# A change to a kernel

A Trainium2 kernel in raw Bass. Each change is traced through the code before it is run; then its result is given, and at the end why.

## The inputs

From the reference program:

~~~python
kernel_name = 'mk_decoder_postln_d2_seqx_r4_7dc2b3'
~~~

The reference program's inputs, by name, type and shape:

~~~text
x: float32 [8, 256, 512]
ctx_1024: float32 [8, 256, 256]
mask_BxS2_bf1: bool [8, 256]
L0_attn_wq: float32 [512, 512]
L0_attn_wk: float32 [512, 512]
L0_attn_wv: float32 [512, 512]
L0_attn_wo: float32 [512, 512]
L0_xattn_Wq: float32 [512, 512]
L0_xattn_bq: float32 [512]
L0_xattn_Wk: float32 [256, 512]
L0_xattn_bk: float32 [512]
L0_xattn_Wv: float32 [256, 512]
L0_xattn_bv: float32 [512]
L0_xattn_Wkv_dca: float32 [256, 1024]
L0_xattn_bkv_dca: float32 [1024]
L0_xattn_qn_w: float32 [32]
L0_xattn_qn_b: float32 [32]
L0_xattn_kn_w: float32 [32]
L0_xattn_kn_b: float32 [32]
L0_xattn_kn_dca_w: float32 [32]
L0_xattn_kn_dca_b: float32 [32]
L0_xattn_Wo: float32 [512, 512]
L0_xattn_bo: float32 [512]
L0_ffn_W_g: float32 [2048, 512]
L0_ffn_W_u: float32 [2048, 512]
L0_ffn_W_d: float32 [512, 2048]
L1_attn_Wq: float32 [512, 2048]
L1_attn_bq: float32 [2048]
L1_attn_Wk: float32 [512, 128]
L1_attn_bk: float32 [128]
L1_attn_Wv: float32 [512, 128]
L1_attn_bv: float32 [128]
L1_attn_Wo: float32 [2048, 512]
L1_attn_bo: float32 [512]
L1_xattn_Wq: float32 [512, 2048]
L1_xattn_Wk: float32 [256, 1024]
L1_xattn_Wv: float32 [256, 1024]
L1_xattn_Wo: float32 [2048, 512]
L1_ffn_w_fc: float32 [2048, 512]
L1_ffn_w_proj: float32 [512, 2048]
~~~

## The kernel

This version passes the check below. Parts that the changes do not touch are left out, as marked.

~~~python
from contextlib import ExitStack
import numpy as np
import concourse.bass as bass
from concourse import mybir
F32 = mybir.dt.float32
F32R = mybir.dt.float32r
BF16 = mybir.dt.bfloat16
I32 = mybir.dt.int32
U8 = mybir.dt.uint8
ALU = mybir.AluOpType
ACT = mybir.ActivationFunctionType
AX = mybir.AxisListType
RED = bass.bass_isa.ReduceOp
P = 128
B, S, D = 8, 256, 512
KD = D // P
QT = S // P
C = 256
KC = C // P
# ... lines 20 to 23 left out
class Batch:
    def __init__(self, c, i=None, pairs=0):
        self.c, self.i, self.pairs = c, i, pairs
    def plus(self, d):
        return Batch(self.c + d, self.i, self.pairs)
    @property
    def parity(self):
        return self.c % 2
    @property
    def turn(self):
        return self.c // B
    @property
    def members(self):
        return [self.c + 2 * k for k in range(self.pairs)] if self.i is not None else [self.c]
    def affine(self, values, waited=True):
        if self.i is None or len(values) == 1:
            return values[0]
        slope = values[-1] - values[-2]
        base = max(v - slope * k for k, v in enumerate(values))
        assert base > 0 or not waited, values
        return base + self.i * slope if slope else base
    def columns(self, scale, shift, size):
        at = (scale * (self.c % B) + shift) * size
        if self.i is None:
            return slice(at, at + size)
# ... lines 49 to 59 stand in the diff
        self.place = {r: {} for r in rings}
        self.before = {r: {} for r in rings}
        self.buffer = {r: {} for r in rings}
        total = {e: 0 for e in events}
        for b, jobs in self.slots:
            local = {r: 0 for r in rings}
            number = {r: sum(job[0] in kinds for job in jobs) for r, (_, kinds) in rings.items()}
            for job in jobs:
                key = (job[0], b + job[1], *job[2:])
                for e, weight in events.items():
                    w = weight.get(job[0], 0)
                    w = w(key[1] // B) if callable(w) else w
# ... lines 72 to 86 left out
    def done(self, event, batch, kind, *args):
        got = [self.count[event].get((kind, m, *args)) for m in batch.members]
        if all(g is None for g in got):
            return None
        assert None not in got, (event, kind, args, got)
        return batch.affine(got)
# ... lines 93 to 98 left out
    def freed(self, ring, event, batch, kind, *args, of=None):
        keys = [self.before[ring][(kind, m, *args)] for m in batch.members]
        if keys[0] is None and batch.i is None:
            return None
        if of is not None:
            keys = [None if k is None else of(k) for k in keys]
        got = [0 if k is None else self.count[event][k] for k in keys]
        value = batch.affine(got)
        return None if isinstance(value, int) and value == 0 else value
    def walk(self, eng, do):
# ... lines 109 to 120 stand in the diff
        for job in self.epilogue:
            do(job, Batch(B * len(self.firsts) - 1 + job[1]))
def nonzero(value):
    return not isinstance(value, int) or value > 0
def passes(hi_lo_a, hi_lo_b):
    (ah, al), (bh, bl) = hi_lo_a, hi_lo_b
    return [(ah, bh), (ah, bl), (al, bh)]
def split_high(eng, out, in_, scale=1.0):
    return eng.activation(out, in_, ACT.Copy, scale=scale)
def split_low(eng, out, in_, high, scale=1.0):
    if scale == 1.0:
        return eng.tensor_tensor(out, in_, high.bitcast(F32), ALU.subtract)
    return eng.scalar_tensor_tensor(out, in_, scale, high.bitcast(F32), ALU.mult, ALU.subtract)
def inverse_root_column(eng, linked, n, half, root, tmp):
    eng.tensor_scalar(root.bitcast(I32), half.bitcast(I32), -0.5, RSQRT_SEED, ALU.mult, ALU.add).then_inc(linked, 1)
    for step in range(3):
        eng.wait_ge(linked, n + 2 * step + 1)
        eng.tensor_scalar(tmp, root, root, half, ALU.mult, ALU.mult).then_inc(linked, 1)
# ... lines 139 to 142 left out
def norm_statistics(eng, linked, n, y, st, eps):
# ... lines 144 to 148 left out
    eng.tensor_scalar(st[:, 8:9], st[:, 7:8], eps, 0.5, ALU.add, ALU.mult).then_inc(linked, 1)
    eng.wait_ge(linked, n + 3)
    return eng.tensor_scalar(st[:, 9:10].bitcast(I32), st[:, 8:9].bitcast(I32), -0.5, POSITIVE_SEED, ALU.mult, ALU.add)
def newton_root(eng, rooting, n, half, root, tmp, three_halves):
    for step in range(3):
        if step:
            eng.wait_ge(rooting, n + 4 * step)
        eng.tensor_tensor(tmp, root, half, ALU.mult).then_inc(rooting, 1)
        eng.wait_ge(rooting, n + 4 * step + 1)
        eng.tensor_tensor(tmp, tmp, root, ALU.mult).then_inc(rooting, 1)
        eng.wait_ge(rooting, n + 4 * step + 2)
        eng.tensor_tensor(tmp, three_halves, tmp, ALU.subtract).then_inc(rooting, 1)
        eng.wait_ge(rooting, n + 4 * step + 3)
        ins = eng.tensor_tensor(root, root, tmp, ALU.mult)
        if step < 2:
            ins.then_inc(rooting, 1)
# ... lines 165 to 168 left out
def norm_apply(eng, y, out, st):
    return eng.tensor_scalar(out, y, st[:, 6:7], st[:, 9:10], ALU.subtract, ALU.mult)
def add_head(eng, out, probs, values):
    for kt, (high, low) in enumerate(probs):
# ... lines 173 to 180 left out
def step_lists(number, lags, batch_jobs, front):
# ... lines 182 to 192 left out
    def slot(prev, nxt):
        return [job for s in range(number) for job in step(s, prev, nxt)]
    tail = [job for s in range(number, max(batch_jobs) + 1) for job in step(s, False, False)]
    prologue = [(k[0], 0, *k[1:]) for s in sorted(front) for k in front[s]]
    return prologue, slot(False, True), slot(True, True), slot(True, False), tail
def prepare_transposed(nc, g, name, w, sources, behind):
    loaded = [g.sem(f"{name}_w{n}_loaded") for n in range(len(sources))]
    turned, high, low = g.sem(name + "_w_turned"), g.sem(name + "_w_high"), g.sem(name + "_w_low")
    tiles = [(n, it) for n in range(len(sources)) for it in range(KD)]
    with nc.sbuf_tensor(name + "_raw", [P, len(sources), KD, D], F32) as raw, nc.Block() as block:
        @block.sync
        def _(eng):
            for n, src in enumerate(sources):
                eng.dma_start(raw[:, n, :, :], src.rearrange("(o p) i -> p o i", p=P)).then_inc(loaded[n], 16)
# ... lines 207 to 209 left out
        def _(eng):
            for k, (n, it) in enumerate(tiles):
                if it == 0:
                    eng.wait_ge(loaded[n], 16)
# ... lines 214 to 218 left out
                ins.then_inc(turned, 1)
        @block.scalar
        def _(eng):
            for k, (n, it) in enumerate(tiles):
                eng.wait_ge(turned, k + 1)
                split_high(eng, w[n][0][:, it, :], g.R[:, k % g.NR, :]).then_inc(high, 1)
# ... lines 225 to 229 left out
def self_attention_0(nc, g, x, wq, wk, wv, wo):
    H, HD = 16, 32
# ... lines 232 to 235 left out
    NS = 4 * NU
# ... lines 237 to 239 left out
    front = {0: [("xload",)], 3: [("xt", 0)], 4: [("xt", 1)], 5: [("q", 0)], 8: [("q", 1)], 9: [("k", 0)], 10: [("k", 1)],
             12: [("v", 0)], 13: [("v", 1)]}
    prologue, first, middle, last, tail = step_lists(NS, lags, tile_jobs, front)
    ring = ("xt", "q", "k", "v", "pt", "at", "out")
    halves = ("xt", "q", "k", "v", "pt", "at")
    plan = Plan(
        prologue, first, middle, last, tail,
        events={"full": dict.fromkeys(ring, 1), "high": dict.fromkeys(halves, 1), "low": dict.fromkeys(ring, 1),
                "score": {"score": 1}, "max": {"max": 1}, "exp": {"exp": 1}, "av": {"av": 1},
                "norm": {"norm": 1}, "copied": {"xload": 1}, "stats": {"out": 1}, "rooting": {"out": POOL_ROOT_STEPS},
                "root": {"out": 1}, "link": {"norm": 3, "out": STATISTICS_STEPS, "fin": 1}},
        rings={"R": (g.NR, ring), "P": (NP, {"exp": lambda u, r: 4 * u + r}), "T": (NT, {"pt": lambda u, r: 4 * u + r}), "S": (3, {"score": score_bank})})
    with ExitStack() as mem:
        def sb(name, shape, dt=F32):
            return mem.enter_context(nc.sbuf_tensor("a0_" + name, shape, dt))
        def pair(name, shape):
            return sb(name + "_hi", shape, F32R), sb(name + "_lo", shape, F32R)
        w_q, w_k, w_v, w_o = w = [pair(n, [P, KD, D]) for n in ("wq", "wk", "wv", "wo")]
# ... lines 258 to 263 left out
        xT = pair("xT", [P, KD, S])
# ... lines 265 to 274 left out
        st = sb("st", [P, 12])
        rden = sb("rden", [P, H])
        full, high, low = g.sem("a0_bank_full"), g.sem("a0_high_split"), g.sem("a0_bank_done")
        scored, maxed, exped = g.sem("a0_scores_ready"), g.sem("a0_max_ready"), g.sem("a0_probs_ready")
        added, normed = g.sem("a0_heads_added"), g.sem("a0_heads_ready")
        copied, linked = g.sem("a0_x_copied"), g.sem("a0_link")
        gathered, rooting, rooted = g.sem("a0_variance_ready"), g.sem("a0_root_steps"), g.sem("a0_root_ready")
        block = mem.enter_context(nc.Block())
        @block.tensor
        def _(eng):
            def do(job, b):
# ... lines 286 to 342 left out
                if kind == "av":
# ... lines 344 to 347 left out
                    if gr == 0 and r == 0:
                        eng.wait_ge(low, plan.done("low", b, "v", 1))
                        prev = plan.done("norm", b, "norm", 0) if qt else plan.done("norm", b.plus(-1), "norm", 1)
# ... lines 351 to 471 left out
def sum_products(eng, out, steps, start=True, stop=True):
# ... lines 473 to 475 left out
def prepare_natural(nc, g, name, loads, centred, splits, prefetched=None, behind=((), ())):
    ready, high, low = [g.sem(f"{name}_w_{n}") for n in ("centred", "high", "low")]
    loaded = prefetched or g.sem(name + "_w_loaded")
# ... lines 479 to 516 left out
def cross_attention_0(nc, g, ctx, a):
    H, HD, NDCA = 16, 32, 16
# ... lines 519 to 525 left out
    NS = 4 * NU
# ... lines 527 to 533 left out
    front = {0: [("load",), ("copy", 0), ("yt",)], 2: [("k", 0)], 3: [("xt", 0), ("copy", 1)], 4: [("kn", 0)], 5: [("k", 1)],
             6: [("kt", 0)], 7: [("kn", 1), ("xt", 1)], 8: [("kt", 1)], 10: [("q", 0)], 11: [("q", 1)], 12: [("qn", 0)],
             13: [("qt", 0), ("qn", 1)], 14: [("v", 0)], 15: [("v", 1)]}
    prologue, first, middle, last, tail = step_lists(NS, lags, batch_jobs, front)
# ... lines 538 to 540 left out
    plan = Plan(
        prologue, first, middle, last, tail,
        events={"full": dict.fromkeys(ring, 1), "high": dict.fromkeys(halves, 1), "low": dict.fromkeys(ring, 1),
                "score": {"score": 1}, "max": {"max": 1}, "exp": {"exp": 1}, "av": {"av": 1},
                "norm": {"norm": 1}, "copied": {"copy": 1}, "loaded": {"load": 16},
                "square": {"q": 1, "k": 1}, "normal": {"qn": 1, "kn": 1}, "affine": {"qt": 1, "kt": 1},
# ... lines 547 to 550 left out
    with ExitStack() as mem:
        def sb(name, shape, dt=F32):
            return mem.enter_context(nc.sbuf_tensor("x0_" + name, shape, dt))
        def pair(name, shape):
            return sb(name + "_hi", shape, F32R), sb(name + "_lo", shape, F32R)
        w_q, w_o = pair("wq", [P, KD, D]), pair("wo", [P, KD, D])
        w_k, w_v, w_dk, w_dv = (pair(n, [P, KC, D]) for n in ("wk", "wv", "wdk", "wdv"))
# ... lines 558 to 564 left out
        yT = pair("yT", [P, KC, S])
        ydT = pair("ydT", [P, KC, P])
        with ExitStack() as raws:
# ... lines 568 to 602 left out
            filled, scaled, stacked = g.sem("x0_constants"), g.sem("x0_norms_scaled"), g.sem("x0_bias_stacked")
# ... lines 604 to 631 left out
        xT = pair("xT", [P, KD, S])
# ... lines 633 to 646 left out
        st = [sb(f"st{t}", [P, 12]) for t in range(QT)]
        rden = sb("rden", [P, H])
        full, high, low = g.sem("x0_bank_full"), g.sem("x0_high_split"), g.sem("x0_bank_done")
        scored, maxed, exped = g.sem("x0_scores_ready"), g.sem("x0_max_ready"), g.sem("x0_probs_ready")
        added, normed = g.sem("x0_heads_added"), g.sem("x0_heads_ready")
        copied, loaded, linked = g.sem("x0_x_copied"), g.sem("x0_ctx_loaded"), g.sem("x0_link")
        squared, affined = g.sem("x0_squares_ready"), g.sem("x0_affine_ready")
        gathered, rooting, rooted = g.sem("x0_variance_ready"), g.sem("x0_root_steps"), g.sem("x0_root_ready")
# ... lines 655 to 673 left out
        def _(eng):
            def do(job, b):
# ... lines 676 to 684 left out
                if kind in ("q", "k"):
                    eng.wait_ge(gathered, plan.done("stats", b, kind, *a))
                    half, root, tmp = (hst[kind + str(a[0])][:, n, :] for n in range(3))
# ... lines 688 to 704 left out
        def _(eng):
            def do(job, b):
# ... lines 707 to 762 left out
                if kind == "av":
# ... lines 764 to 766 left out
                    if gr == 0 and r == 0:
                        eng.wait_ge(low, plan.done("low", b, "v", 1))
                        prev = plan.done("norm", b, "norm", 0) if qt else plan.done("norm", b.plus(-1), "norm", 1)
# ... lines 770 to 807 left out
        def _(eng):
            def do(job, b):
                kind, a = job[0], job[2:]
                if kind in ("qt", "kt"):
# ... lines 812 to 818 left out
                    for lo_c, hi_c, wb, n in cols:
                        ins = eng.activation(dst[:, :, lo_c:hi_c], src[:, :, lo_c:hi_c], ACT.Identity,
                                             scale=wb[:, n:n + 1], bias=wb[:, n + 1:n + 2])
# ... lines 822 to 858 left out
        def _(eng):
            def do(job, b):
# ... lines 861 to 866 left out
                if kind in ("q", "k"):
                    eng.wait_ge(squared, plan.done("square", b, kind, *a))
                    n = plan.start("link", b, 1, kind, *a)
                    half, root = (hst[kind + str(a[0])][:, n, :] for n in range(2))
# ... lines 871 to 932 left out
def prepare_signs(nc, g, w_gate, w_up, w_down, gateT, upT, downT):
    NBUF = 3
    HT = 4 * KD
    chunks = [(w, c) for w in range(3) for c in range(4)]
    loaded = [g.sem(f"f0_w_loaded{i}") for i in range(NBUF)]
    positive, signed = g.sem("f0_w_positive"), g.sem("f0_w_signed")
    turned, copied = g.sem("f0_w_turned"), g.sem("f0_w_copied")
# ... lines 940 to 995 left out
def ternary_ffn_0(nc, g, w_gate, w_up, w_down, prefetch):
    HT = 4 * KD
    LAG = 3
    NP = 4
    def slot(prev, nxt):
        jobs = []
        for m in range(HT):
            jobs.append(("up", 0, m))
            if m:
                jobs.append(("hid", 0, m - 1))
            if m >= LAG:
                jobs.append(("down", 0, m - LAG))
            if prev and m in (1, 2):
                jobs.append(("fin", -1, m - 1))
            if prev and m in (4, 5):
                jobs.append(("apply", -1, m - 4))
            if nxt and m in (6, 7):
                jobs.append(("ln", 1, m - 6))
            if nxt and m in (9, 11):
                jobs.append(("round", 1, (m - 9) // 2))
            if nxt and m in (12, 14):
                jobs.append(("qt", 1, (m - 12) // 2))
        jobs.append(("hid", 0, HT - 1))
        return jobs + [("down", 0, m) for m in range(HT - LAG, HT)]
# ... lines 1020 to 1022 left out
    plan = Plan(
        [("ln", 0, 0), ("ln", 0, 1), ("round", 0, 0), ("round", 0, 1), ("qt", 0, 0), ("qt", 0, 1)],
        slot(False, True), slot(True, True), slot(True, False),
        [("fin", 0, 0), ("fin", 0, 1), ("apply", 0, 0), ("apply", 0, 1)],
        events={"full": dict.fromkeys(ring, 1), "free": dict.fromkeys(frees, 1), "quant": {"round": 1},
                "turned": {"qt": 1}, "z": {"up": 1}, "silu": {"up": 1}, "high": {"hid": 1}, "low": {"hid": 1},
# ... lines 1029 to 1035 left out
    with ExitStack() as mem:
        def sb(name, shape, dt=F32):
            return mem.enter_context(nc.sbuf_tensor("f0_" + name, shape, dt))
# ... lines 1039 to 1054 left out
        st = {n: [sb(f"st_{n}{t}", [P, 12]) for t in range(QT)] for n in ("ln", "fin")}
        full, free, quantised = g.sem("f0_bank_full"), g.sem("f0_bank_free"), g.sem("f0_x_rounded")
        turned, zed, silued = g.sem("f0_x_turned"), g.sem("f0_gate_scaled"), g.sem("f0_gate_ready")
        high, low, downed = g.sem("f0_high_split"), g.sem("f0_low_split"), g.sem("f0_down_added")
        summed, linked, filled = g.sem("f0_sum_ready"), g.sem("f0_link"), g.sem("f0_ones_filled")
        gathered, rooting, rooted = g.sem("f0_variance_ready"), g.sem("f0_root_steps"), g.sem("f0_root_ready")
# ... lines 1061 to 1209 left out
        self.loads, self.loaded = loads, g.sem(name + "_w_loaded")
# ... lines 1211 to 1221 left out
def self_attention_1(nc, g, w, prefetch):
    NHEADS, HD = 16, 128
    SCALE = 1.0 / HD
    def slot(prev, nxt):
        p, n = (lambda *j: [j] if prev else []), (lambda *j: [j] if nxt else [])
        return (n("load", 1) + [("score", 0), ("max", 0)] + n("xt", 1, 0) + p("av", -1) + n("xt", 1, 1) + [("exp", 0)]
                + p("out", -1, 0) + n("kq", 1) + p("out", -1, 1) + [("scale", 0)] + n("v", 1) + p("fin", -1, 0)
                + [("pt", 0)] + p("fin", -1, 1))
    ring = ("xt", "kq", "v", "pt", "av", "out")
    halves = ("xt", "kq", "v", "pt", "av")
    plan = Plan(
        [("load", 0), ("xt", 0, 0), ("xt", 0, 1), ("kq", 0), ("v", 0)], slot(False, True), slot(True, True),
        slot(True, False), [("av", 0), ("out", 0, 0), ("out", 0, 1), ("fin", 0, 0), ("fin", 0, 1)],
        events={"full": dict.fromkeys(ring, 1), "high": dict.fromkeys(halves, 1), "low": dict.fromkeys(ring, 1),
                "score": {"score": 1}, "max": {"max": 1}, "exp": {"exp": 1}, "scaled": {"scale": 1},
                "copied": {"load": 1}, "link": {"max": 1, "scale": 1, "out": STATISTICS_STEPS, "fin": 1},
                "stats": {"out": 1}, "rooting": {"out": POOL_ROOT_STEPS}, "root": {"out": 1}},
        rings={"R": (4, ring)})
    with ExitStack() as mem:
        def sb(name, shape, dt=F32):
            return mem.enter_context(nc.sbuf_tensor("a1_" + name, shape, dt))
        def pair(name, shape):
            return sb(name + "_hi", shape, F32R), sb(name + "_lo", shape, F32R)
        w_k, w_v, w_o = pair("wk", [P, KD, HD]), pair("wv", [P, KD, HD]), pair("wo", [P, D])
# ... lines 1246 to 1264 left out
        xT = pair("xT", [P, KD, S])
# ... lines 1266 to 1272 left out
        st = [sb(f"st{t}", [P, 12]) for t in range(QT)]
        full, high, low = g.sem("a1_bank_full"), g.sem("a1_high_split"), g.sem("a1_bank_done")
        scored, maxed, exped = g.sem("a1_scores_ready"), g.sem("a1_max_ready"), g.sem("a1_exp_ready")
        scaled, copied, linked = g.sem("a1_probs_ready"), g.sem("a1_x_copied"), g.sem("a1_link")
        gathered, rooting, rooted = g.sem("a1_variance_ready"), g.sem("a1_root_steps"), g.sem("a1_root_ready")
# ... lines 1278 to 1291 left out
        def _(eng):
            def do(job, b):
# ... lines 1294 to 1337 left out
                if kind == "out":
                    eng.wait_ge(low, plan.done("low", b, "av"))
# ... lines 1340 to 1355 left out
        def _(eng):
            def do(job, b):
                kind, a = job[0], job[2:]
                if kind == "load":
                    if (count := plan.done("full", b.plus(-2), "xt", 1)) is not None:
                        eng.wait_ge(full, count)
                    eng.activation(xs[b.parity][:, :, :].rearrange("p t d -> p (t d)"),
                                   g.x[:, b.columns(1, 0, QT * D)], ACT.Copy).then_inc(copied, 1)
                if kind in halves:
# ... lines 1365 to 1370 left out
                    ins.then_inc(high, 1)
                if kind == "exp":
                    eng.wait_ge(maxed, plan.done("max", b, "max"))
# ... lines 1374 to 1376 left out
                    ins.then_inc(exped, 1)
            plan.walk(eng, do)
        @block.vector
        def _(eng):
            def do(job, b):
                kind, a = job[0], job[2:]
                if kind in halves:
                    eng.wait_ge(high, plan.done("high", b, kind, *a))
# ... lines 1385 to 1390 left out
                if kind == "max":
                    eng.wait_ge(scored, plan.done("score", b, "score"))
# ... lines 1393 to 1396 left out
                    eng.tensor_scalar(nmax[:, :], nmax[:, :], SCALE, None, ALU.mult).then_inc(maxed, 1)
                if kind == "scale":
                    eng.wait_ge(exped, plan.done("exp", b, "exp"))
# ... lines 1400 to 1405 left out
                    ins.then_inc(scaled, 1)
                if kind == "out":
# ... lines 1408 to 1411 left out
                    eng.tensor_tensor(x_tile, g.R[:, plan.buf("R", b, "out", t), :], x_tile, ALU.add).then_inc(low, 1)
                    eng.wait_ge(low, plan.done("low", b, "out", t))
                    eng.tensor_copy(st[t][:, 11:12], g.three_halves[:, :])
                    norm_statistics(eng, linked, n, x_tile, st[t], 1e-5).then_inc(gathered, 1)
                if kind == "fin":
                    t, = a
                    x_tile = g.x[:, b.columns(QT, t, D)]
                    eng.wait_ge(rooted, plan.done("root", b, "out", t))
                    norm_apply(eng, x_tile, x_tile, st[t]).then_inc(linked, 1)
            plan.walk(eng, do)
class RawProjections(Prefetch):
    def __init__(self, nc, g, mem, wq, wk, wv, wo, heads=4, kv_heads=2):
        super().__init__(g, "x1", [])
        self.sources, self.q_width, self.kv_width = (wq, wk, wv, wo), heads * P, kv_heads * P
        self.q, self.o, self.k, self.v = (mem.enter_context(nc.sbuf_tensor("x1_raw_" + n, shape, F32)) for n, shape in (
            ("q", [P, KD, heads * P]), ("o", [P, heads, D]), ("k", [P, KC, kv_heads * P]), ("v", [P, KC, kv_heads * P])))
        self.loads = self.of_turn(0)
    def of_turn(self, turn):
        wq, wk, wv, wo = self.sources
        qcols = slice(turn * self.q_width, (turn + 1) * self.q_width)
        kcols = slice(turn * self.kv_width, (turn + 1) * self.kv_width)
        tiles = "(k p) n -> p k n"
        return [(self.q[:, :, :], wq[:, qcols].rearrange(tiles, p=P)), (self.k[:, :, :], wk[:, kcols].rearrange(tiles, p=P)),
                (self.v[:, :, :], wv[:, kcols].rearrange(tiles, p=P)), (self.o[:, :, :], wo[qcols, :].rearrange(tiles, p=P))]
def cross_attention_1(nc, g, ctx, mask, raw):
# ... lines 1437 to 1447 stand in the diff
            + p("av", -1, 1) + n("v", 1)
            + [("score", 0, 1, 1), ("max", 0, 0, 1), ("exp", 0, 0, 1)] + p("out", -1, 0) + [("pt", 0, 0)]
# ... lines 1450 to 1466 stand in the diff
                    "whigh": {"qkv": 1, "o": 1}, "wlow": {"qkv": 1, "o": 1}, "qkvloaded": {"qkv": 48}, "oloaded": {"o": 16}},
            rings={"R": (4, ring), "T": (NT, {"pt": lambda h: h})}, turns=NPASS)
    with ExitStack() as mem:
        def sb(name, shape, dt=F32):
# ... lines 1471 to 1477 stand in the diff
        with nc.sbuf_tensor("x1_mask8", [P, B * S], U8) as mask8, nc.Block() as block:
            loaded8, made, cleared = g.sem("x1_mask_loaded"), g.sem("x1_mask_made"), g.sem("x1_row_made")
            @block.sync
            def _(eng):
                eng.dma_start(mask8[:, :], mask.rearrange("b s -> (b s)").partition_broadcast(P)).then_inc(loaded8, 16)
            @block.vector
            def _(eng):
                eng.wait_ge(loaded8, 16)
                eng.tensor_scalar(masked[:, :], mask8[:, :], 1.0, -NEG, ALU.subtract, ALU.mult).then_inc(made, 1)
                eng.tensor_reduce(some[:, :], mask8[:, :].rearrange("p (b s) -> p b s", b=B), AX.X,
                                  ALU.max).then_inc(made, 1)
            @block.gpsimd
            def _(eng):
                eng.memset(first_row[:, :], 0.0).then_inc(cleared, 1)
                eng.wait_ge(cleared, 1)
                eng.memset(first_row[0:1, :], 1.0).then_inc(cleared, 1)
# ... lines 1494 to 1500 stand in the diff
        probs = [[sb(f"probs{t}{r}", [P, 2, S]) for r in range(2)] for t in range(QT)]
        probsT = [pair(f"probsT{i}", [P, QT, S]) for i in range(NT)]
        oT = pair("oT", [P, NH, S])
        nmax = sb("nmax", [P, QT, 2, 2])
# ... lines 1505 to 1512 stand in the diff
        def tensor_job(eng, job, b):
            kind, a = job[0], job[2:]
            if kind in ring:
                bank = g.R[:, plan.buf("R", b, kind, *a), :]
                if (count := plan.freed("R", "low", b, kind, *a)) is not None:
                    eng.wait_ge(low, count)
            if kind == "xt":
                eng.wait_ge(copied, plan.done("copied", b, "load"))
                for kt in range(KD):
                    ins = eng.transpose(bank[:, kt * P:(kt + 1) * P], xs[b.parity][:, a[0], kt * P:(kt + 1) * P], g.ident[:, :])
                ins.then_inc(full, 1)
            if kind == "yt":
                eng.wait_ge(loaded, plan.done("loaded", b, "load"))
                for k in range(KC):
                    for t in range(QT):
                        ins = eng.transpose(bank[:, k * S + t * P:k * S + (t + 1) * P], ys[:, t, k * P:(k + 1) * P],
# ... lines 1529 to 1551 stand in the diff
                t, r = a
                eng.wait_ge(low, plan.done("low", b, "q", r))
                if (count := plan.done("exp", b.plus(-1), "exp", t, r)) is not None:
                    eng.wait_ge(exped, count)
                for j in range(2):
                    out = g.S[:, 2 * t + r, j * S:(j + 1) * S]
                    eng.matmul(out, first_row[:, :], masked[:, b.columns(1, 0, S)], start=True, stop=False)
                    steps = [(qh[:, 2 * r + j, t * P:(t + 1) * P], kh[:, r, :])
                             for qh, kh in passes(qT[b.parity], kT[b.parity])]
                    ins = sum_products(eng, out, steps, start=False)
                ins.then_inc(scored, 1)
            if kind == "pt":
                h, = a
                eng.wait_ge(scaled, plan.done("scaled", b, "scale", QT - 1, h // 2))
# ... lines 1566 to 1570 left out
            if kind == "av":
                r, = a
                eng.wait_ge(low, plan.done("low", b, "pt", 2 * r + 1))
                for j in range(2):
                    pT = probsT[plan.buf("T", b, "pt", 2 * r + j)]
                    steps = [(vh[:, kt, r * HD:(r + 1) * HD], ph[:, kt, :]) for kt in range(QT)
                             for vh, ph in passes(V[b.parity], pT)]
                    ins = sum_products(eng, bank[:, j * S:(j + 1) * S], steps)
                ins.then_inc(full, 1)
            if kind == "out":
                t, = a
                if b.turn:
                    eng.wait_ge(w_low, plan.done("wlow", Batch(B * b.turn), "o"))
                eng.wait_ge(low, plan.done("low", b, "av", 1))
                steps = [(oh[:, h, t * P:(t + 1) * P], wh[:, h, :]) for h in range(NH) for oh, wh in passes(oT, w_o)]
                sum_products(eng, bank, steps).then_inc(full, 1)
        def parts(kind, b, a):
# ... lines 1588 to 1596 stand in the diff
                return half, *(t[:, :, :] for t in (kT if kind == "k" else V)[b.parity])
            if kind == "av":
                return half, *(t[:, 2 * a[0]:2 * a[0] + 2, :] for t in oT)
            return half, *(t[:, :, :] for t in probsT[plan.buf("T", b, "pt", *a)])
        def scalar_job(eng, job, b):
            kind, a = job[0], job[2:]
            if kind in ("qkv", "o"):
                eng.wait_ge(full, plan.done("full", b.plus(-1), *(("q", 1) if kind == "qkv" else ("out", 1))))
                if kind == "qkv":
                    eng.wait_ge(full, plan.done("full", b.plus(-1), "v"))
                    eng.wait_ge(w_qkv_loaded, plan.done("qkvloaded", b, "qkv"))
                else:
                    eng.wait_ge(w_o_loaded, plan.done("oloaded", b, "o"))
                for src, hi, _ in weight_splits(kind):
                    ins = split_high(eng, hi, src)
# ... lines 1612 to 1617 stand in the diff
                t, r = a
                eng.wait_ge(maxed, plan.done("max", b, "max", t, r))
                for j in range(2):
                    ins = eng.activation(probs[t][r][:, j, :], g.S[:, 2 * t + r, j * S:(j + 1) * S], ACT.Exp,
                                         bias=nmax[:, t, r, j:j + 1], accum_out=total[:, t, r, j:j + 1])
                ins.then_inc(exped, 1)
        def vector_job(eng, job, b):
            kind, a = job[0], job[2:]
            if kind in ("qkv", "o"):
# ... lines 1627 to 1630 left out
            if kind in halves:
                src, hi, lo = parts(kind, b, a)
                eng.wait_ge(high, plan.done("high", b, kind, *a))
                split_low(eng, lo, src, hi, SCALE if kind == "q" else 1.0).then_inc(low, 1)
            if kind == "max":
                t, r = a
                eng.wait_ge(scored, plan.done("score", b, "score", t, r))
                eng.tensor_reduce(nmax[:, t, r, :], g.S[:, 2 * t + r, :].rearrange("p (j k) -> p j k", j=2), AX.X,
                                  ALU.max, negate=True).then_inc(maxed, 1)
            if kind == "scale":
                t, r = a
                eng.wait_ge(exped, plan.done("exp", b, "exp", t, r))
                n = plan.start("link", b, 1, "scale", t, r)
                if nonzero(n):
                    eng.wait_ge(linked, n)
                eng.reciprocal(total[:, t, r, :], total[:, t, r, :]).then_inc(linked, 1)
                eng.wait_ge(linked, n + 1)
                eng.tensor_scalar(total[:, t, r, :], total[:, t, r, :], some[:, b.columns(1, 0, 1)], None,
                                  ALU.mult).then_inc(rtotalled, 1)
            if kind == "out":
# ... lines 1651 to 1659 stand in the diff
                        eng.wait_ge(linked, n)
                    eng.tensor_tensor(sums, bank, sums, ALU.add).then_inc(low, 1)
                    eng.wait_ge(low, plan.done("low", b, "out", t))
                    eng.tensor_copy(st[t][:, 11:12], g.three_halves[:, :])
                    norm_statistics(eng, linked, n, sums, st[t], 1e-5).then_inc(gathered, 1)
# ... lines 1665 to 1674 stand in the diff
                                g.x[:, b.columns(1, 0, QT * D)]).then_inc(copied, 1)
            if kind == "out" and b.turn == final:
                t, = a
                eng.wait_ge(gathered, plan.done("stats", b, "out", t))
                norm_root(eng, rooting, plan.start("rooting", b, POOL_ROOT_STEPS, "out", t, waited=False), st[t],
                          g.three_halves[:, :]).then_inc(rooted, 1)
            if kind == "scale":
                t, r = a
                eng.wait_ge(rtotalled, plan.done("rtotal", b, "scale", t, r))
                eng.tensor_tensor(probs[t][r][:, :, :], probs[t][r][:, :, :],
                                  total[:, t, r, :].unsqueeze(2).to_broadcast([P, 2, S]), ALU.mult).then_inc(scaled, 1)
        def sync_job(eng, job, b):
            if job[0] in ("qkv", "o") and b.turn < final:
                eng.wait_ge(w_low, plan.done("wlow", b, job[0]))
# ... lines 1689 to 1699 stand in the diff
        prepare_natural(nc, g, "x1", raw.loads, [], weight_splits("qkv") + weight_splits("o"), prefetched=raw.loaded)
        block = mem.enter_context(nc.Block())
        @block.tensor
        def _(eng):
# ... lines 1704 to 1722 left out
def round_e4m3(eng, linked, n, lifted, value, tmp, out):
    eng.tensor_scalar(lifted.bitcast(I32), lifted.bitcast(I32), EXPONENT, HALF_BIT, ALU.bitwise_and, ALU.bitwise_or).then_inc(linked, 1)
    eng.wait_ge(linked, n + 1)
    eng.scalar_tensor_tensor(tmp, lifted, LEAST, value, ALU.max, ALU.add).then_inc(linked, 1)
    eng.wait_ge(linked, n + 2)
    return eng.scalar_tensor_tensor(out, lifted, LEAST, tmp, ALU.max, ALU.subtract, reverse1=True)
def fp8_ffn_1(nc, g, w_fc, w_proj, out):
    HT = 4 * KD
# ... lines 1731 to 1734 left out
    def slot(prev, nxt):
        jobs = []
        for m in range(HT // 2):
            jobs.append(("up", 0, m))
            if prev and m in (1, 3):
                jobs.append(("fin", -1, m // 2))
            if prev and m in (4, 6):
                jobs.append(("apply", -1, m // 2 - 2))
            if m >= LAG:
                jobs.append(("down", 0, m - LAG))
        return jobs + [("down", 0, m) for m in range(HT // 2 - LAG, HT // 2)]
    plan = Plan(
        [], slot(False, True), slot(True, True), slot(True, False), [("fin", 0, 0), ("fin", 0, 1), ("apply", 0, 0), ("apply", 0, 1)],
        events={"full": {"up": 1}, "relu": {"up": 1}, "square": {"up": 1}, "round": {"up": 1}, "down": {"down": 1},
                "sum": {"fin": 1}, "link": {"up": 2, "fin": STATISTICS_STEPS, "apply": 1},
                "stats": {"fin": 1}, "rooting": {"fin": POOL_ROOT_STEPS}, "root": {"fin": 1}},
        rings={"R": (4, ("up",)), "H": (NP, ("up",)), "Z": (2, ("up",))})
    with ExitStack() as mem:
        def sb(name, shape, dt=F32):
            return mem.enter_context(nc.sbuf_tensor("f1_" + name, shape, dt))
        xT, fcT = sb("xT", [P, KD, B * S], BF16), sb("fcT", [P, KD, HT * P], BF16)
        projT = sb("projT", [P, HT, D], BF16)
        amax = sb("amax", [P, 4])
        scale, inverse = sb("scale", [P, 4]), sb("inverse", [P, 4])
        lifted = sb("lift", [P, 4])
        scaled = sb("scaled", [P, 4])
        chunks = [(w, c) for w in (X, FC, PROJ) for c in range(4)]
        with ExitStack() as raws:
# ... lines 1763 to 1765 left out
            tmp = raws.enter_context(nc.sbuf_tensor("f1_w_tmp", [P, W], F32))
            rounded = [raws.enter_context(nc.sbuf_tensor(f"f1_w_rounded{i}", [P, W], BF16)) for i in range(2)]
            loaded = [g.sem(f"f1_w_loaded{i}") for i in range(2)]
            maxed, reduced, ready = g.sem("f1_amax_ready"), g.sem("f1_amax_reduced"), g.sem("f1_scales_ready")
            lifted_s, rounded_s, linked = g.sem("f1_w_scaled"), g.sem("f1_w_rounded"), g.sem("f1_w_link")
            turned, copied = g.sem("f1_w_turned"), g.sem("f1_w_copied")
            with nc.Block() as block:
# ... lines 1773 to 1775 left out
                def _(eng):
                    eng.dma_start(raw[0][:, :, :].rearrange("p c (j d) -> p (c j) d", j=4),
                                  w_fc.rearrange("(j p) d -> p j d", p=P)).then_inc(loaded[0], 16)
                    eng.dma_start(raw[1][:, :, :], w_proj.rearrange("(c p) h -> p c h", p=P)).then_inc(loaded[1], 16)
                @block.vector
                def _(eng):
                    chain = 0
                    for w in (X, FC, PROJ):
                        if w != X:
                            eng.wait_ge(loaded[w - FC], 16)
                        src = g.x[:, :] if w == X else raw[w - FC][:, :, :].rearrange("p c n -> p (c n)")
                        eng.tensor_reduce(amax[:, w:w + 1], src, AX.X, ALU.max, apply_absolute_value=True).then_inc(maxed, 1)
# ... lines 1788 to 1791 left out
                        eng.reciprocal(inverse[:, w:w + 1], scale[:, w:w + 1]).then_inc(linked, 1)
# ... lines 1793 to 1795 left out
                        for n in [n for n, (v, _) in enumerate(chunks) if v == w]:
                            eng.wait_ge(lifted_s, n + 1)
                            if n >= 2:
                                eng.wait_ge(turned, 2 * (n - 1))
# ... lines 1800 to 1810 left out
                def _(eng):
                    def scale_chunk(n):
# ... lines 1813 to 1817 left out
                        eng.activation(lift[n % 2][:, :], source(w, c), ACT.Copy,
                                       scale=lifted[:, w:w + 1]).then_inc(lifted_s, 1)
# ... lines 1820 to 1908 left out
        st = [sb(f"st{t}", [P, 12]) for t in range(QT)]
        full, relued, squared = g.sem("f1_bank_full"), g.sem("f1_relu_ready"), g.sem("f1_square_ready")
        rounded, downed, summed, linked = g.sem("f1_hidden_ready"), g.sem("f1_down_added"), g.sem("f1_sum_ready"), g.sem("f1_link")
        stored = g.sem("out_stored")
        gathered, rooting, rooted = g.sem("f1_variance_ready"), g.sem("f1_root_steps"), g.sem("f1_root_ready")
# ... lines 1914 to 1939 left out
        def _(eng):
            def do(job, b):
                if job[0] == "up":
# ... lines 1943 to 1945 left out
                    eng.activation(relu[z][:, :], g.R[:, plan.buf("R", b, "up", m), :], ACT.Relu,
                                   scale=scaled[:, 2:3]).then_inc(relued, 1)
# ... lines 1948 to 2008 left out
        self.S = banks[:, 4:8, :]
# ... lines 2010 to 2015 left out
    def sb(self, name, shape, dt=F32):
        return self.mem.enter_context(self.nc.sbuf_tensor(name, shape, dt))
# ... lines 2018 to 2078 left out
~~~

## The check

Each version is built for the chip and then run in the instruction-level simulator with its race detector on. The run must end, and the outputs must be finite and agree with the reference within bounds. A version can fail by a data race, a semaphore race, a deadlock, NaN or inf, wrong values, a read of memory that it has not written, or a refusal by the build. The simulator fills memory that was never written with NaN and refuses most reads of bytes that still belong to an earlier tile.

## Change 1, to the kernel above

~~~diff
--- before.py
+++ after.py
@@ -49,11 +49,11 @@
         return bass.ds(self.i * (2 * scale * size) + at, size)
 class Plan:
     def __init__(self, prologue, first, middle, last, epilogue, events, rings, turns=1):
-        self.firsts, self.lasts = (first, last) if turns > 1 else ([first], [last])
-        self.prologue, self.middle, self.epilogue = prologue, middle, epilogue
+        self.firsts, self.middles, self.lasts = (first, middle, last) if turns > 1 else ([first], [middle], [last])
+        self.prologue, self.epilogue = prologue, epilogue
         self.slots = [(0, prologue)]
         for turn in range(turns):
-            self.slots += [(B * turn, self.firsts[turn])] + [(B * turn + b, middle) for b in range(1, B - 1)]
+            self.slots += [(B * turn, self.firsts[turn])] + [(B * turn + b, self.middles[turn]) for b in range(1, B - 1)]
             self.slots += [(B * turn + B - 1, self.lasts[turn])]
         self.slots += [(B * turns - 1, epilogue)]
         self.count = {e: {} for e in events}
@@ -109,12 +109,12 @@
         for job in self.prologue:
             do(job, Batch(job[1]))
         pairs = (B - 2) // 2
-        for turn, (first, last) in enumerate(zip(self.firsts, self.lasts)):
+        for turn, (first, middle, last) in enumerate(zip(self.firsts, self.middles, self.lasts)):
             for job in first:
                 do(job, Batch(B * turn + job[1]))
             with eng.Fori(0, pairs) as i:
                 for c in (1, 2):
-                    for job in self.middle:
+                    for job in middle:
                         do(job, Batch(B * turn + c, i, pairs).plus(job[1]))
             for job in last:
                 do(job, Batch(B * turn + B - 1 + job[1]))
@@ -1437,11 +1437,11 @@
     NPASS, NH, NKV, HD = 4, 4, 2, 128
     SCALE = float(1.0 / np.float32(np.sqrt(HD)))
     NT = 2
-    def slot(prev, nxt, qkv=False, o=False):
-        p, n = (lambda *j: [j] if prev else []), (lambda *j: [j] if nxt else [])
+    def slot(prev, nxt, fresh, qkv=False, o=False):
+        p, n, f = (lambda *j: [j] if prev else []), (lambda *j: [j] if nxt else []), (lambda *j: [j] if fresh else [])
         return (
-            n("load", 1) + [("score", 0, 0, 0)] + ([("qkv", 1)] if qkv else []) + p("max", -1, 1, 1) + n("yt", 1) + p("exp", -1, 1, 1) + p("av", -1, 0)
-            + n("k", 1) + p("scale", -1, 1, 1) + n("xt", 1, 0) + n("xt", 1, 1)
+            n("load", 1) + [("score", 0, 0, 0)] + ([("qkv", 1)] if qkv else []) + p("max", -1, 1, 1) + f("yt", 1) + p("exp", -1, 1, 1) + p("av", -1, 0)
+            + n("k", 1) + p("scale", -1, 1, 1) + f("xt", 1, 0) + f("xt", 1, 1) + f("park", 1)
             + [("score", 0, 1, 0), ("max", 0, 0, 0), ("exp", 0, 0, 0)] + n("q", 1, 0) + [("scale", 0, 0, 0)]
             + p("pt", -1, 2) + p("pt", -1, 3)
             + [("score", 0, 0, 1), ("max", 0, 1, 0), ("exp", 0, 1, 0)] + n("q", 1, 1) + [("scale", 0, 1, 0)]
@@ -1450,17 +1450,19 @@
             + [("scale", 0, 0, 1)] + p("out", -1, 1) + [("pt", 0, 1)] + p("fin", -1, 0) + p("fin", -1, 1) + ([("o", 0)] if o else []))
     ring = ("xt", "yt", "q", "k", "v", "pt", "av", "out")
     halves = ("xt", "yt", "q", "k", "v", "pt", "av")
-    front = [("load", 0), ("xt", 0, 0), ("xt", 0, 1), ("yt", 0), ("k", 0), ("q", 0, 0), ("v", 0), ("q", 0, 1)]
+    front = [("load", 0), ("xt", 0, 0), ("xt", 0, 1), ("yt", 0), ("park", 0), ("k", 0), ("q", 0, 0), ("v", 0), ("q", 0, 1)]
     tail = [("max", 0, 1, 1), ("exp", 0, 1, 1), ("av", 0, 0), ("scale", 0, 1, 1), ("pt", 0, 2), ("pt", 0, 3), ("av", 0, 1),
             ("out", 0, 0), ("out", 0, 1), ("fin", 0, 0), ("fin", 0, 1)]
     final = NPASS - 1
-    firsts = [slot(turn > 0, True, o=turn > 0) for turn in range(NPASS)]
-    lasts = [slot(True, turn < final, qkv=turn < final) for turn in range(NPASS)]
+    firsts = [slot(turn > 0, True, turn == 0, o=turn > 0) for turn in range(NPASS)]
+    middles = [slot(True, True, turn == 0) for turn in range(NPASS)]
+    lasts = [slot(True, turn < final, False, qkv=turn < final) for turn in range(NPASS)]
     plan = Plan(
-            front, firsts, slot(True, True), lasts, tail,
+            front, firsts, middles, lasts, tail,
             events={"full": dict.fromkeys(ring, 1), "high": dict.fromkeys(halves, 1), "low": dict.fromkeys(ring, 1),
                     "score": {"score": 1}, "max": {"max": 1}, "exp": {"exp": 1}, "rtotal": {"scale": 1},
-                    "scaled": {"scale": 1}, "copied": {"load": 1}, "loaded": {"load": 16},
+                    "scaled": {"scale": 1}, "copied": {"load": lambda turn: turn == 0},
+                    "loaded": {"load": 16}, "parked": {"park": 16},
                     "link": {"scale": 1, "out": lambda turn: STATISTICS_STEPS * (turn == final), "fin": lambda turn: turn == final},
                     "stats": {"out": lambda turn: turn == final}, "root": {"out": lambda turn: turn == final},
                     "rooting": {"out": lambda turn: POOL_ROOT_STEPS * (turn == final)},
@@ -1471,7 +1473,7 @@
             return mem.enter_context(nc.sbuf_tensor("x1_" + name, shape, dt))
         def pair(name, shape):
             return sb(name + "_hi", shape, F32R), sb(name + "_lo", shape, F32R)
-        acc = sb("acc", [P, B * QT * D])
+        parked = nc.dram_tensor("x1_parked", [B, P, 2, (KD + KC) * S], F32, kind="Internal").ap()
         masked = sb("masked", [P, B * S], BF16)
         some = sb("some", [P, B])
         first_row = sb("first_row", [P, P], BF16)
@@ -1494,7 +1496,9 @@
         w_q, w_o = pair("wq", [P, KD, NH * HD]), pair("wo", [P, NH, D])
         w_k, w_v = pair("wk", [P, KC, NKV * HD]), pair("wv", [P, KC, NKV * HD])
         xs, ys = [sb(f"xs{i}", [P, QT, D]) for i in range(2)], sb("ys", [P, QT, C])
-        xT, yT = pair("xT", [P, KD, S]), pair("yT", [P, KC, S])
+        turned = [sb(f"turned{i}", [P, 2, (KD + KC) * S], F32R) for i in range(2)]
+        xT = [tuple(t[:, n, 0:KD * S].rearrange("p (k n) -> p k n", k=KD) for n in range(2)) for t in turned]
+        yT = [tuple(t[:, n, KD * S:(KD + KC) * S].rearrange("p (k n) -> p k n", k=KC) for n in range(2)) for t in turned]
         qT = [pair(f"qT{i}", [P, NH, S]) for i in range(2)]
         kT = [pair(f"kT{i}", [P, NKV, S]) for i in range(2)]
         V = [pair(f"V{i}", [P, QT, NKV * HD]) for i in range(2)]
@@ -1505,8 +1509,8 @@
         total = sb("total", [P, QT, 2, 2])
         st = [sb(f"st{t}", [P, 12]) for t in range(QT)]
         names = ("bank_full", "high_split", "bank_done", "scores_ready", "max_ready", "exp_ready", "rtotal_ready",
-                 "probs_ready", "x_copied", "ctx_loaded", "link", "variance_ready", "root_steps", "root_ready")
-        full, high, low, scored, maxed, exped, rtotalled, scaled, copied, loaded, linked, gathered, rooting, rooted = (
+                 "probs_ready", "x_copied", "ctx_loaded", "parked", "link", "variance_ready", "root_steps", "root_ready")
+        full, high, low, scored, maxed, exped, rtotalled, scaled, copied, loaded, parked_s, linked, gathered, rooting, rooted = (
             g.sem("x1_" + n) for n in names)
         w_qkv_loaded, w_o_loaded = g.sem("x1_next_qkv_loaded"), g.sem("x1_next_o_loaded")
         w_high, w_low = g.sem("x1_next_high_split"), g.sem("x1_next_low_split")
@@ -1529,23 +1533,31 @@
                                             g.ident[:, :])
                 ins.then_inc(full, 1)
             if kind == "q":
-                eng.wait_ge(low, plan.done("low", b, "xt", 1))
+                if b.turn == 0:
+                    eng.wait_ge(low, plan.done("low", b, "xt", 1))
+                else:
+                    eng.wait_ge(loaded, plan.done("loaded", b, "load"))
                 for j in range(2):
                     h = 2 * a[0] + j
-                    steps = [(wh[:, kt, h * HD:(h + 1) * HD], xh[:, kt, :]) for kt in range(KD) for wh, xh in passes(w_q, xT)]
+                    steps = [(wh[:, kt, h * HD:(h + 1) * HD], xh[:, kt, :])
+                             for kt in range(KD) for wh, xh in passes(w_q, xT[b.parity])]
                     ins = sum_products(eng, bank[:, j * S:(j + 1) * S], steps)
                 ins.then_inc(full, 1)
             if kind == "k":
                 if b.turn:
                     eng.wait_ge(w_low, plan.done("wlow", Batch(B * b.turn), "qkv"))
-                eng.wait_ge(low, plan.done("low", b, "yt"))
+                if b.turn == 0:
+                    eng.wait_ge(low, plan.done("low", b, "yt"))
+                else:
+                    eng.wait_ge(loaded, plan.done("loaded", b, "load"))
                 for n in range(NKV):
-                    steps = [(wh[:, k, n * HD:(n + 1) * HD], yh[:, k, :]) for k in range(KC) for wh, yh in passes(w_k, yT)]
+                    steps = [(wh[:, k, n * HD:(n + 1) * HD], yh[:, k, :])
+                             for k in range(KC) for wh, yh in passes(w_k, yT[b.parity])]
                     ins = sum_products(eng, bank[:, n * S:(n + 1) * S], steps)
                 ins.then_inc(full, 1)
             if kind == "v":
                 for t in range(QT):
-                    steps = [(yh[:, k, t * P:(t + 1) * P], wh[:, k, :]) for k in range(KC) for yh, wh in passes(yT, w_v)]
+                    steps = [(yh[:, k, t * P:(t + 1) * P], wh[:, k, :]) for k in range(KC) for yh, wh in passes(yT[b.parity], w_v)]
                     ins = sum_products(eng, bank[:, t * NKV * HD:(t + 1) * NKV * HD], steps)
                 ins.then_inc(full, 1)
             if kind == "score":
@@ -1588,9 +1600,9 @@
             bank = g.R[:, plan.buf("R", b, kind, *a), :]
             half = bank.rearrange("p (m n) -> p m n", m=2)
             if kind == "xt":
-                return bank.rearrange("p (m n) -> p m n", m=KD), *(t[:, :, a[0] * P:(a[0] + 1) * P] for t in xT)
+                return bank.rearrange("p (m n) -> p m n", m=KD), *(t[:, :, a[0] * P:(a[0] + 1) * P] for t in xT[b.parity])
             if kind == "yt":
-                return half, *(t[:, :, :] for t in yT)
+                return half, *(t[:, :, :] for t in yT[b.parity])
             if kind == "q":
                 return half, *(t[:, 2 * a[0]:2 * a[0] + 2, :] for t in qT[b.parity])
             if kind in ("k", "v"):
@@ -1612,6 +1624,9 @@
                 ins.then_inc(w_high, 1)
             if kind in halves:
                 src, hi, _ = parts(kind, b, a)
+                if kind == "yt" or (kind == "xt" and a[0] == 0):
+                    if (count := plan.done("parked", b.plus(-2), "park")) is not None:
+                        eng.wait_ge(parked_s, count)
                 eng.wait_ge(full, plan.done("full", b, kind, *a))
                 split_high(eng, hi, src, SCALE if kind == "q" else 1.0).then_inc(high, 1)
             if kind == "exp":
@@ -1651,9 +1666,9 @@
                 t, = a
                 eng.wait_ge(full, plan.done("full", b, "out", t))
                 bank = g.R[:, plan.buf("R", b, "out", t), :]
-                sums = acc[:, b.columns(QT, t, D)]
+                sums = g.x[:, b.columns(QT, t, D)]
                 if b.turn < final:
-                    eng.tensor_tensor(sums, bank, g.x[:, b.columns(QT, t, D)] if b.turn == 0 else sums, ALU.add).then_inc(low, 1)
+                    eng.tensor_tensor(sums, bank, sums, ALU.add).then_inc(low, 1)
                 else:
                     n = plan.start("link", b, STATISTICS_STEPS, "out", t)
                     if nonzero(n):
@@ -1665,10 +1680,10 @@
             if kind == "fin" and b.turn == final:
                 t, = a
                 eng.wait_ge(rooted, plan.done("root", b, "out", t))
-                norm_apply(eng, acc[:, b.columns(QT, t, D)], g.x[:, b.columns(QT, t, D)], st[t]).then_inc(linked, 1)
+                norm_apply(eng, g.x[:, b.columns(QT, t, D)], g.x[:, b.columns(QT, t, D)], st[t]).then_inc(linked, 1)
         def pool_job(eng, job, b):
             kind, a = job[0], job[2:]
-            if kind == "load":
+            if kind == "load" and b.turn == 0:
                 if (count := plan.done("full", b.plus(-2), "xt", 1)) is not None:
                     eng.wait_ge(full, count)
                 eng.tensor_copy(xs[b.parity][:, :, :].rearrange("p t d -> p (t d)"),
@@ -1689,11 +1704,21 @@
                 for n, (place, source) in enumerate(raw.of_turn(b.turn + 1)):
                     if (n == 3) == (job[0] == "o"):
                         eng.dma_start(place, source).then_inc(w_o_loaded if n == 3 else w_qkv_loaded, 16)
-            if job[0] == "load":
+            if job[0] == "load" and b.turn == 0:
                 if (count := plan.done("full", b.plus(-1), "yt")) is not None:
                     eng.wait_ge(full, count)
                 src = ctx.rearrange("b (t p) c -> p b t c", p=P)[:, b.columns(1, 0, 1)]
                 eng.dma_start(ys[:, :, :], src.rearrange("p b t c -> p (b t) c")).then_inc(loaded, 16)
+            if job[0] == "park":
+                eng.wait_ge(low, plan.done("low", b, "yt"))
+                eng.dma_start(parked_row(b), turned[b.parity].bitcast(F32).rearrange("p n c -> p (n c)")).then_inc(parked_s, 16)
+            if job[0] == "load" and b.turn:
+                if b.turn == 1 and b.i is None and b.c == B:
+                    eng.wait_ge(parked_s, 16 * B)
+                eng.wait_ge(full, plan.done("full", b.plus(-2), "q", 1))
+                eng.dma_start(turned[b.parity].bitcast(F32).rearrange("p n c -> p (n c)"), parked_row(b)).then_inc(loaded, 16)
+        def parked_row(b):
+            return parked[b.columns(1, 0, 1)].rearrange("b p n c -> p (b n c)")
         def weight_splits(kind):
             pairs = [(raw.q, w_q), (raw.k, w_k), (raw.v, w_v)] if kind == "qkv" else [(raw.o, w_o)]
             return [(r[:, :, :], w[0][:, :, :], w[1][:, :, :]) for r, w in pairs]
~~~

### Trace

1. Hunks in order.
 - `Plan.__init__` and `walk`: one `middle` list per turn.
 - `slot`: new argument `fresh`; `yt`, `xt` and the new job `park` appear only when it is set, `load` still under `nxt`.
 - `front`, `firsts`, `middles`, `lasts`, events: `park` added; `copied` counts only in turn 0; `loaded` counts 16 per `load` in every turn; new event `parked`.
 - Memory: `acc` removed; DRAM `x1_parked` added; `xT`, `yT` become two parities of views into `turned0`, `turned1`.
 - Semaphores: `parked_s` added.
 - Tensor jobs: `q` and `k` wait on `low` in turn 0 and on `loaded` later; `q`, `k`, `v` read by parity.
 - `parts`: parity for `xt`, `yt`.
 - Scalar: wait on `parked_s` of batch b-2 before overwriting.
 - Vector `out`/`fin`: sums live in `g.x`.
 - Pool `load`: turn 0 only.
 - Sync: `ctx` load in turn 0, `park` DMA, reload DMA in later turns; `parked_row`.

2. Plan lists. `self.middles[turn]` feeds both the counts and `walk`. For the other plans `turns=1` gives `[middle]`. For this plan four lists meet `turns=NPASS`=4. With B=8, pairs=3: c=1 covers batches 1,3,5 and c=2 covers 2,4,6, each with the same list, so counts are affine inside one turn. Closed by `zip(self.firsts, self.middles, self.lasts)`.

3. Which batches are fresh? `front` makes 0; first slot of turn 0 makes 1; middles of turn 0 make 2 to 7; the last slot has `fresh` False and issues `load` for 8 but no `yt`, `xt` or `park`. So there are eight parks, 128 increments in all, matching `16 * B`. In turn 1 and later no `xt`, `yt` or `park` exists. The condition `b.c == B` with `b.i is None` is met by the last slot of turn 0 (7+1=8), the first reload. The total is right.

4. Space. Removed: `acc`, 8·2·512·4 = 32768 bytes, and the old `xT`, `yT` pairs, 8192+4096 = 12288. Added: 2·2·1536·4 = 24576. The net is 20480 bytes less per partition. Space does not tighten.

5. Park, batch 0. Order in `front`: xt 0, xt 1, yt, park. The wait is `eng.wait_ge(low, plan.done("low", b, "yt"))`. `low` is raised by the Vector engine in job order: xt0 → 1, xt1 → 2, yt → 3. Waiting for 3 covers both xt splits. High halves precede, since `split_low` waits on `high`. Batch 0 is sound.

6. Park, batch 1. Is yt still last? The slot reads `f("yt", 1) + p("exp", -1, 1, 1) + p("av", -1, 0)`, then `n("k", 1) + p("scale", -1, 1, 1) + f("xt", 1, 0) + f("xt", 1, 1) + f("park", 1)`. Here yt comes before xt. After `front` the `low` count is 7 (xt, xt, yt, k, q, v, q). In slot 0, without prev jobs: yt → 8, k → 9, xt0 → 10, xt1 → 11. The park of batch 1 therefore waits for 8, while the last write of its source is counted at 11.
 The DMA source is `turned[b.parity].bitcast(F32).rearrange("p n c -> p (n c)")`, all 2·1536 columns, including columns 0 to 1023 of each half, which are xT. Those are written by `split_high` on the Scalar engine and `split_low` on the Vector engine for xt 0 and xt 1, at low 10 and 11.

7. Does some other wait hold the sync engine? Its earlier jobs are the load of batch 0, the park of batch 0 and the load of batch 1, which waits for `full` of yt 0. None involves xt of batch 1. The printed `sync_job` has no wait between `low` reaching 8 and the DMA. In the other direction, the Scalar engine waits on `parked_s` only for `b.plus(-2)`; for batch 1 that is batch -1, so `done` gives None and no wait is issued. Even for later batches the guard names park b-2, not park b. So the DMA read of turned1's xT and the xt 1 splits are unordered both ways.
 It is the same in middle trips. For b+1=2: yt, av, k, then xt0, xt1; the park passes at yt while three further `low` counts are missing before xt1. The DMA copies the previous parity user's xT, or a mixture.

8. Could the bytes for batch 1 be unwritten or NaN instead? `turned1` is freshly allocated and its xT part has no printed writer before xt 1 0. Whether those bytes held another phase's finite data cannot be formed from the printed lines. Either way, the conflicting write by Scalar and Vector follows with nothing ordering it.

9. Reload in later turns. The wait is `plan.done("full", b.plus(-2), "q", 1)`. Who last reads `turned[b.parity]`? In the slot, `n("q", 1, 1)` is followed by `p("av", -1, 1) + n("v", 1)`, and `v` reads `yT[b.parity]`. So v of b-2 is issued after the awaited q 1. Example b=10: the wait ends when q 1 of batch 8 is done, while v of batch 8 is still to read yT[0]. Sync runs only `load` there, so it can arrive early. This is a second data race, write after read. In `front`, v precedes q 1, so only batch 0's order would suit that wait.

10. Semaphore `loaded`. Load m in a later turn needs only q 1 of m-2, so load m-1 can still be in flight. The Trainium skill's page on DMA warns that two DMAs in flight on one semaphore let a wait be met by the later one's early increments. `k` of m-1 waits at 16·m with both open, so a semaphore race is possible. It comes after step 6's place, or is less certain.

11. In-place sums. `out` of batch b writes g.x columns of b. The pool reads those columns at the load of b, and xt waits `copied`, then q, score, av and out follow. The read is ordered before the write. `fin` reads and writes the same `g.x` columns elementwise, the same range exactly. This closes on `eng.wait_ge(copied, plan.done("copied", b, "load"))`.

12. The xs buffer: the pool waits for `full` of xt 1 of b-2, which exists in turn 0. `copied` is not queried in later turns, since xt is absent. Closed.

13. Scalar overwrite guard. `kind == "yt"` and xt 0 wait for park b-2; xt 1 follows on the same queue, and Vector's low halves wait on `high`. The count guards the right park but does not cure step 6.

14. Operands. The DMA is F32 to F32 through the bitcast, in `[128, 3072]` form on both sides, between DRAM and SBUF, and issued from SP. `parked_row` is defined before any block walks. Whether a bitcast taken straight from the SBUF tensor is accepted is builder behaviour that no printed line settles; no fault is shown.

15. Ranking. Met first: the park of batch 1, whose DMA reads xT with only yt's `low` count awaited, while the Scalar and Vector splits of xt write it; this holds on every schedule because nothing orders them. After it come the reload against `v` and the shared `loaded` count. Wrong parked values would follow if the run continued, but the unordered access should be reported first. The forecast is a data race.

Verdict before the run: it fails with a data race (chance of passing: 4 in 100).

### Result

The version failed with a data race.

~~~text
RaceCondition: Single-core race (core 0)
WRITE(x1_turned1) without proper synchronization with prior op READ(x1_turned1) that updates x1_parked to 32, but this WRITE only waited on x1_parked >= 16. The prior op is SDMA packets on HWDGE queue of SP (qSPDynamicHW) engines 0,1,2,3,4,5,6,7,8,9,10,11,12,13,14,15 (#91 on engine 0).
Prior Instruction I-22049 :  SP DMACopy wait:S[x1_bank_done]>=8 out=[dt.float32@x1_parked_set+393216:[[3072, 128], [1, 3072]]] in=[dt.float32@x1_turned1_set:[[3072, 128], [1, 3072]]] queue=qSPDynamicHW mode=Copy oob_is_err=True cce_op=AluOpType.bypass single_packet=False ant_dge_precooked=True  update:S[x1_parked]+=16
Current Instruction I-19128 : ACT Activation wait:S[x1_bank_full]>=10 out=[dt.float32r@x1_turned1_set:[[3072, 128], [256, 4], [1, 128]]] in=[dt.float32@banks_set+1024:[[4096, 128], [1, 512]], 0, 1, 0] func=ActivationFunctionType.Copy  update:S[x1_high_split]++1
~~~

## Trying a fix

Step 6 found it: I-22049 is batch 1's park, waiting for `x1_bank_done` 8 (yt) and raising `x1_parked` to 32; I-19128 writes xt 0 at `x1_bank_full` 10. The park must also await xt 1, count 11. Steps 9 and 10's slips are mended too.

~~~diff
--- before.py
+++ after.py
@@ -1711,4 +1711,7 @@
                 eng.dma_start(ys[:, :, :], src.rearrange("p b t c -> p (b t) c")).then_inc(loaded, 16)
             if job[0] == "park":
+                if (count := plan.done("parked", b.plus(-1), "park")) is not None:
+                    eng.wait_ge(parked_s, count)
+                eng.wait_ge(low, plan.done("low", b, "xt", 1))
                 eng.wait_ge(low, plan.done("low", b, "yt"))
                 eng.dma_start(parked_row(b), turned[b.parity].bitcast(F32).rearrange("p n c -> p (n c)")).then_inc(parked_s, 16)
@@ -1716,5 +1719,6 @@
                 if b.turn == 1 and b.i is None and b.c == B:
                     eng.wait_ge(parked_s, 16 * B)
-                eng.wait_ge(full, plan.done("full", b.plus(-2), "q", 1))
+                eng.wait_ge(loaded, plan.done("loaded", b.plus(-1), "load"))
+                eng.wait_ge(full, plan.done("full", b.plus(-2), "v"))
                 eng.dma_start(turned[b.parity].bitcast(F32).rearrange("p n c -> p (n c)"), parked_row(b)).then_inc(loaded, 16)
         def parked_row(b):
~~~

Each park now follows both xt splits and yt in either job order. The reload follows `v`, the last reader of its buffer from batch 6 on. Parks and reloads each wait for the preceding DMA, so increments not counted by a wait come after the counted ones. The added waits name earlier work, so no cycle appears, and no space is added. The remaining risk is bank turnover in left-out lines once the rings shrink after turn 0. Chance of passing: 84 in 100.

The patched version passed the check.

The run confirms that awaiting both yt and xt 1 before each park removes the reported pair; the patched version was not run on a chip. The fault is cured: the copy still runs, after its writers. The reload and semaphore waits passed with the rest, and no run tested them alone. Given up is the overlap of one reload with the next. The rings do not shrink after turn 0: they keep their size, and only the list of jobs that use ring `R` becomes shorter.

## Why change 1 failed

A DMA that copies a whole buffer has to be ordered after every job that fills it. Here the Vector engine's ordered count shows which of them is last, and each slot list sets its own order. Before the change there was no park, and xT was split again in every turn.

A chip would be harmed too: the DMA can store stale or mixed xT, which later turns reload.

The trace in hindsight. Steps 6 and 7 decided it. At least two details are false. The first is step 9's example, batch 10. Sync does not run only `load` there. At the end of slot 8 it runs the `o` job and waits for `w_low`. That split follows `full` of out 1 of batch 7, which the Tensor queue issues after v of batch 8 and of batch 9.

The first batch whose reload nothing orders after `v` is 12: it waits for q 1 of batch 10, and v of batch 10 comes later. The second is step 10's sentence that load m "needs only q 1 of m-2", which is too wide: load 8 also waits for every park, and load 10 for the `o` split, so load 7 and load 9 have landed before them. The weakness of `loaded` that step 10 names holds for other loads, such as load 9. The result settles step 14's doubt: the bitcast source built.

Step 9's race, reload against `v`, was not run by itself; the patched version awaits `v`. Step 10's weakness of `loaded` was not run either. In the patched version each park waits for the park before it and each reload for the load before it. Increments that a wait did not count therefore come after those that it counted, which makes them safe.

To carry over. When a DMA copies a whole buffer filled by several jobs, check in each slot list, prologue and steady slots separately, that the wait covers the last of those jobs.
